# A change to a kernel

A Trainium2 kernel in raw Bass. Each change is traced through the code before it is run; then its result is given, and at the end why.

## The inputs

The reference program's inputs, by name, type and shape:

~~~text
x: float32 [2, 1024, 256]
ctx_1024: float32 [2, 77, 256]
L0_attn_ln_w: float32 [256]
L0_attn_ln_b: float32 [256]
L0_attn_in_proj_w: float32 [1160, 256]
L0_attn_conv_w: float32 [640, 1, 4]
L0_attn_conv_b: float32 [640]
L0_attn_dt_bias: float32 [8]
L0_attn_A_log: float32 [8]
L0_attn_D_skip: float32 [8]
L0_attn_norm_w: float32 [512]
L0_attn_out_proj_w: float32 [256, 512]
L0_ffn_gate_w: float32 [64, 256]
L0_ffn_gate_b: float32 [64]
L0_ffn_w1: float32 [64, 176, 256]
L0_ffn_w2: float32 [64, 256, 176]
L0_ffn_w3: float32 [64, 176, 256]
L0_ffn_ws1: float32 [352, 256]
L0_ffn_ws2: float32 [256, 352]
L0_ffn_ws3: float32 [352, 256]
~~~

## The kernel

This version passes the check below. Parts that the changes do not touch are left out, as marked.

~~~python
from contextlib import ExitStack
import numpy as np
import concourse.bass as bass
from concourse import mybir
F32 = mybir.dt.float32
I32 = mybir.dt.int32
U32 = mybir.dt.uint32
BF16 = mybir.dt.bfloat16
ALU = mybir.AluOpType
ACT = mybir.ActivationFunctionType
AX = mybir.AxisListType
P = 128
TOKENS, D = 2048, 256
SEQ = 1024
KD = D // P
TILES = 4
GROUP = TILES * P
GROUPS = TOKENS // GROUP
INNER, STATE, HEADS, HEAD = 512, 64, 8, 64
CONV_DIM, TAPS = INNER + 2 * STATE, 4
CB = CONV_DIM // P
PROJ = 2 * INNER + 2 * STATE + HEADS
CTX = 77
EXPERTS, TOP, CAP, FF = 64, 6, 128, 176
# ... lines 25 to 27 left out
RING, BUF = 8, 4
FIRST, DEEP = TOP, 6
# ... lines 30 to 32 left out
LAST = GROUPS - 1
# ... lines 34 to 39 left out
C_ID, C_LE, C_LT, C_ONE, C_IOTA, C_TOK, C_CARRY, C_PART, C_KEY = 0, 128, 256, 384, 512, 576, 592, 596, 600
C_ALL = C_KEY + EXPERTS
KEY = 2 * EXPERTS * CAP
def constants():
# ... lines 44 to 49 left out
    c[:, C_IOTA:C_IOTA + EXPERTS] = np.arange(EXPERTS)[None, :]
    c[:, C_TOK:C_TOK + TOKENS // P] = i[:, None] + P * np.arange(TOKENS // P)[None, :]
    c[:, C_CARRY:C_CARRY + GROUPS] = (np.arange(GROUPS) * GROUP % SEQ != 0)[None, :]
# ... lines 53 to 62 stand in the diff
    def of(self, g, k=None):
        return (g * self.per + (self.per if k is None else k)) * self.unit
# ... lines 65 to 76 stand in the diff
    TH = TILES * HEADS
    FILLS = 2 * TILES + 2 * TILES + 1
    LIST = FIRST + EXPERTS + RING
    FULL_GROUPS = 2
    SAFE = FULL_GROUPS * GROUP
    with ExitStack() as ctx:
        def sb(name, shape, dt=F32):
            return ctx.enter_context(nc.sbuf_tensor(name, shape, dt))
        def signal(name, per, unit=1, ahead=0):
            return Signal(nc, ctx, name, per, unit, ahead)
        bank = [ctx.enter_context(nc.psum_tensor(f"bank{i}", [P, 512], F32)) for i in range(8)]
        A, B, C, DD = bank[0:2], bank[2:4], bank[4:6], bank[6:8]
        cs = sb("cs", [P, C_ALL])
        ident, le, lt, ones = (cs[:, c:c + P] for c in (C_ID, C_LE, C_LT, C_ONE))
# ... lines 91 to 97 stand in the diff
        conv_b_s = sb("conv_b_s", [P, CB])
        rows8_s = sb("rows8_s", [P, 3, HEADS])
        neg_a = sb("neg_a", [P, HEADS])
        norm_w_s = sb("norm_w_s", [P, INNER // P])
        w_out_s = sb("w_out_s", [P, INNER // P, D])
        gate_s = sb("gate_s", [P, KD, EXPERTS])
# ... lines 104 to 125 left out
        a_s = sb("a_s", [P, TILES, HEADS])
# ... lines 127 to 129 left out
        cum = sb("cum", [P, TILES, HEADS])
        to_end = sb("to_end", [P, TILES, HEADS])
# ... lines 132 to 140 stand in the diff
        state = sb("state", [2 * STATE, TILES + 1, WIDE])
# ... lines 142 to 163 left out
        counts = sb("counts", [P, TILES + 1, EXPERTS], BF16)
# ... lines 165 to 170 left out
        e_num = sb("e_num", [EXPERTS, 6])
        e_hot = sb("e_hot", [EXPERTS, EXPERTS])
        f_hot = sb("f_hot", [EXPERTS, FIRST])
        e_blank = sb("e_blank", [1, RING])
        e_list_i = sb("e_list_i", [1, LIST + 1], I32)
# ... lines 176 to 193 left out
        yo = over(zs, 0, [P, RING, D])
        def up_weights(q, k, n):
            lo = k * W_UP + n * P
            return w_ring[q][:, lo:lo + (P if n < 2 else W_UP - 2 * P)]
# ... lines 198 to 204 stand in the diff
        s_second = signal("s_second", TILES, 16)
# ... lines 206 to 221 left out
        s_z = signal("s_z", TILES)
# ... lines 223 to 236 left out
        s_xs = signal("s_xs", TILES)
        s_btok = signal("s_btok", 1)
# ... lines 239 to 250 stand in the diff
        m_y = signal("m_y", TILES)
# ... lines 252 to 255 left out
        s_yoff = signal("s_yoff", TILES * HEADS)
# ... lines 257 to 285 left out
        s_elg = signal("s_elg", TILES)
# ... lines 287 to 293 left out
        m_rank = signal("m_rank", TILES)
        s_fits = signal("s_fits", 2 * TILES)
# ... lines 296 to 306 left out
        m_cnt = signal("m_cnt", 3)
        s_elist = signal("s_elist", 5)
# ... lines 309 to 332 left out
        def half_bank(banks, t):
            return banks[t // 2][:, t % 2 * D:(t % 2 + 1) * D]
        def score(t):
            return C[t // 2][:, t % 2 * P:t % 2 * P + CTX]
# ... lines 337 to 343 stand in the diff
            for g in range(LAST):
                scan(g)
                tail_and_front(g, g + 1)
            finale(LAST)
        def turned(g, t):
            return (DD if g == LAST and t < 2 else B)[t % 2]
# ... lines 350 to 353 left out
        def pair_end(t):
            return t // 2 * 2 + 2
# ... lines 356 to 362 left out
            def of(self, sig, back=0):
                n = self.j + 1 - back
                return n * sig.per * sig.unit if self.turn is None else (self.turn * RING + n) * (sig.per * sig.unit)
# ... lines 366 to 392 left out
        def number_of(engine, at, top, least=0):
            return engine.value_load(e_list_i[0:1, at], min_val=least, max_val=top)
        @block.sync
        def _(sp):
# ... lines 397 to 403 left out
            sp.dma_start(cs[:], cst).then_inc(s_const.sem, 16)
# ... lines 405 to 411 stand in the diff
            sp.dma_start(ws3_s[:], ws3).then_inc(s_shared.sem, 16)
            for n, (lo, hi) in enumerate(SB):
                sp.dma_start(ws2_s[0:hi - lo, n, :], ws2[lo:hi, :]).then_inc(s_shared.sem, 16)
            def fill_rows(lo, hi):
                sp.dma_start(rows_dram[lo * CAP:hi * CAP].rearrange("(n p) w -> p n w", p=P),
                             blank[:].unsqueeze(1).to_broadcast([P, hi - lo, ROW])).then_inc(s_table.sem, 16)
            def fill_sum(lo, hi):
                sp.dma_start(acc[lo * P:hi * P].rearrange("(n p) d -> p n d", p=P),
                             blank[:, 0:D].unsqueeze(1).to_broadcast([P, hi - lo, D])).then_inc(s_second.sem, 16)
            def move_c(g):
                sp.wait_ge(s_conv.sem, s_conv.of(g))
                if g:
                    sp.wait_ge(m_g.sem, m_g.of(g - 1))
# ... lines 425 to 430 stand in the diff
            def scan(g):
                if g:
# ... lines 433 to 435 left out
                sp.dma_start(ctx_s[:], ctx_in[g]).then_inc(ctx_loaded.sem, 16)
                sp.dma_start(ctx_t_s[:], ctx_t[g]).then_inc(ctx_loaded.sem, 16)
                if g:
# ... lines 439 to 452 stand in the diff
                if g == 0:
# ... lines 454 to 460 left out
                if g == 1:
# ... lines 462 to 468 stand in the diff
            def entry(at):
# ... lines 470 to 477 left out
            sp.wait_ge(m_y.sem, m_y.of(LAST))
            for q in range(FIRST):
                load_expert(q, full[q])
            sp.wait_ge(t_yg.sem, t_yg.of(LAST))
# ... lines 482 to 529 left out
        def _(pool):
# ... lines 531 to 621 left out
            def add_early(step):
                rows, index, b = yo[:, step.slot(), :], tab_s[:, step.slot(), :], step.odd()
# ... lines 624 to 671 left out
            def add_rows(step):
                rows, index, b = yo[:, step.slot(-1), :], tab_s[:, step.slot(-1), :], step.odd(-1)
# ... lines 674 to 695 left out
        def _(act):
            act.wait_ge(s_early.sem, s_early.of(0))
            act.activation(neg_a[:], rows8_s[:, 1, :], ACT.Exp).then_inc(s_exp_a.sem, 1)
            def channels(g):
                for t in range(TILES):
# ... lines 701 to 703 left out
                    for k in range(KD):
                        ins = act.activation(xnt[:, k, t * P:(t + 1) * P], DD[t % 2][:, k * P:(k + 1) * P],
# ... lines 706 to 711 left out
            def raw_x(g, c):
# ... lines 713 to 715 left out
                if g and c == 0:
                    act.wait_ge(m_y.sem, m_y.of(g - 1))
# ... lines 718 to 720 left out
                act.activation(conv[:, c, :], DD[c % 2][:], ACT.Identity,
# ... lines 722 to 724 left out
                act.activation(conv[:, c, :], conv[:, c, :], ACT.Silu).then_inc(s_conv.sem, 1)
# ... lines 726 to 737 stand in the diff
                act.activation(b_tok[:].rearrange("p t n -> p (t n)"), C[0][:, 0:TILES * STATE], ACT.Copy).then_inc(s_btok.sem, 1)
            def front(g):
# ... lines 740 to 744 left out
                conv_act(g, 1)
# ... lines 746 to 752 stand in the diff
                act.activation(e_cum[:].rearrange(flat), cum[:].rearrange(flat), ACT.Exp).then_inc(s_ecum.sem, 1)
                act.activation(e_end[:].rearrange(flat), to_end[:].rearrange(flat), ACT.Exp).then_inc(s_ecum.sem, 1)
                for half in range(2):
                    side = slice(half * STATE, (half + 1) * STATE)
# ... lines 757 to 767 stand in the diff
                        act.wait_ge(s_drop.sem, s_drop.of(g, 2 * t + half + 1))
                        pair = m_s[:, t, half * (HEADS // 2):(half + 1) * (HEADS // 2), :]
                        act.activation(pair, pair, ACT.Exp, scale=-1.0).then_inc(s_decay.sem, 1)
# ... lines 771 to 823 left out
            def tail_and_front(g, f):
# ... lines 825 to 836 left out
                conv_act(f, 2)
# ... lines 838 to 846 stand in the diff
                if step.needs(4 - ahead):
                    act.wait_ge(m_h.sem, step.of(m_h, 4 - ahead))
                act.activation(xb_t[:, step.buf(ahead)].rearrange("p k c -> p (k c)"), turned_rows(step, ahead)[:, 0:D],
# ... lines 850 to 898 left out
        def _(dve):
# ... lines 900 to 959 left out
            def dt_after(g):
                dve.wait_ge(s_u.sem, s_u.of(g))
                dve.tensor_scalar(dt_den[:], dt_u[:], 2.0, None, ALU.add).then_inc(s_sq.sem, 1)
                dve.wait_ge(s_sq.sem, s_sq.of(g, 1))
                dve.reciprocal(dt_den[:], dt_den[:]).then_inc(s_sq.sem, 1)
                dve.wait_ge(s_sq.sem, s_sq.of(g, 2))
                dve.tensor_tensor(dt_s[:], dt_u[:], dt_den[:], ALU.mult).then_inc(s_sq.sem, 1)
                dve.wait_ge(s_sq.sem, s_sq.of(g, 3))
                dve.tensor_tensor(dt_q[:], dt_s[:], dt_s[:], ALU.mult).then_inc(s_sq.sem, 1)
                dve.wait_ge(s_sq.sem, s_sq.of(g))
                dve.tensor_scalar(dt_p[:], dt_q[:], ATANH[0], None, ALU.mult).then_inc(s_poly.sem, 1)
                for n, c in enumerate(ATANH[1:]):
                    dve.wait_ge(s_poly.sem, s_poly.of(g, n + 1))
                    dve.scalar_tensor_tensor(out=dt_p[:], in0=dt_p[:], scalar=c, in1=dt_q[:],
                                             op0=ALU.add, op1=ALU.mult).then_inc(s_poly.sem, 1)
                dve.wait_ge(s_poly.sem, s_poly.of(g, len(ATANH)))
                dve.scalar_tensor_tensor(out=dt_p[:], in0=dt_p[:], scalar=1.0, in1=dt_s[:],
                                         op0=ALU.add, op1=ALU.mult).then_inc(s_poly.sem, 1)
                dve.wait_ge(s_poly.sem, s_poly.of(g))
                dve.wait_ge(s_dtv.sem, s_dtv.of(g))
                dve.scalar_tensor_tensor(out=dt[:].rearrange(flat), in0=dt_p[:], scalar=2.0,
                                         in1=dt_relu[:], op0=ALU.mult, op1=ALU.add).then_inc(s_dt.sem, 1)
                dve.wait_ge(s_dt.sem, s_dt.of(g, 1))
                if g == 0:
                    dve.wait_ge(s_wout.sem, s_wout.of(0))
                dve.tensor_tensor(a_s[:], dt[:], neg_a[:].unsqueeze(1).to_broadcast([P, TILES, HEADS]),
                                  ALU.mult).then_inc(s_dt.sem, 1)
# ... lines 987 to 993 left out
            def front(g):
# ... lines 995 to 999 left out
                dve.wait_ge(s_weights.sem, s_weights.of(0))
# ... lines 1001 to 1005 left out
                dve.tensor_copy(lt_b[:], lt).then_inc(s_small.sem, 1)
                dve.tensor_copy(ones_b[:], ones).then_inc(s_small.sem, 1)
# ... lines 1008 to 1010 left out
                first_apply(1)
# ... lines 1012 to 1039 stand in the diff
                if g * GROUP % SEQ == 0:
                    dve.memset(state[:, 0, :], 0.0).then_inc(s_state.sem, 1)
# ... lines 1042 to 1044 left out
                dve.tensor_tensor(gm[:], C[0][:].rearrange("p (t l) -> p t l", t=TILES),
                                  le.unsqueeze(1).to_broadcast([P, TILES, P]), ALU.mult).then_inc(s_gm.sem, 1)
                dve.wait_ge(s_gm.sem, s_gm.of(g))
                inputs(g)
            def masked_decay(g, t):
                dve.wait_ge(s_decay.sem, s_decay.of(g, 2 * t + 2))
                dve.tensor_tensor(m_s[:, t], m_s[:, t],
                                  gm[:, t, :].unsqueeze(1).to_broadcast([P, HEADS, P]), ALU.mult).then_inc(s_m.sem, 1)
# ... lines 1053 to 1143 left out
            def choose(g, tiles=ALL):
# ... lines 1145 to 1167 left out
                if tiles[0] == 0:
                    if g:
                        dve.wait_ge(s_counts.sem, s_counts.of(g - 1))
                    dve.tensor_copy(counts[:, 0, :], counts[:, TILES, :]).then_inc(s_counts.sem, 1)
                for t in tiles:
                    dve.wait_ge(s_chosen.sem, s_chosen.of(g, t + 1))
                    dve.wait_ge(s_counts.sem, s_counts.of(g, t + 1))
                    dve.tensor_tensor(counts[:, t + 1, :], counts[:, t, :], chosen[:, t, :], ALU.add).then_inc(s_counts.sem, 1)
            def shared_mult(g, n):
# ... lines 1177 to 1179 left out
                dve.tensor_tensor(hs[0:hi - lo, n, :], shared_banks(g, n)[1][0:hi - lo, :], hs[0:hi - lo, n, :],
# ... lines 1181 to 1188 stand in the diff
                                             in1=cs[:, C_KEY:C_KEY + EXPERTS], op0=ALU.mult, op1=ALU.add).then_inc(s_fits.sem, 1)
                for t in tiles:
                    dve.wait_ge(s_fits.sem, s_fits.of(g, 2 * t + 2))
# ... lines 1192 to 1195 left out
                for t in tiles:
                    dve.wait_ge(s_order.sem, s_order.of(g, t + 1))
                    dve.tensor_scalar(slot_i[:, g % 2, t, :], top_key[:, t, :], -1.0, float(KEY), ALU.mult, ALU.add).then_inc(s_slot.sem, 1)
# ... lines 1199 to 1205 left out
            active, e_rank = e_num[:, 1:2], e_num[:, 2:3]
            is_full, f_rank, is_early = e_num[:, 3:4], e_num[:, 4:5], e_num[:, 5:6]
            def full_flags():
                dve.wait_ge(m_full.sem, m_full.of(0, 1))
                dve.tensor_scalar(is_full, C[1][0:EXPERTS, 0:1], float(CAP), None, ALU.is_ge).then_inc(s_full.sem, 1)
            def full_order():
                dve.wait_ge(m_full.sem, m_full.of(0, 2))
                dve.tensor_copy(f_rank, C[1][0:EXPERTS, 1:2]).then_inc(s_full.sem, 1)
                dve.wait_ge(s_full.sem, s_full.of(0, 2))
                dve.tensor_scalar(is_early, f_rank, float(FIRST), is_full, ALU.is_lt, ALU.mult).then_inc(s_full.sem, 1)
                dve.tensor_scalar(f_hot[:], cs[0:EXPERTS, C_IOTA:C_IOTA + FIRST], f_rank, is_full,
                                  ALU.is_equal, ALU.mult).then_inc(s_full.sem, 1)
            def full_list():
                dve.wait_ge(m_full.sem, m_full.of(0, 3))
                dve.tensor_scalar(e_list_i[:, 0:FIRST], C[1][0:1, 0:FIRST], float(EXPERTS), None, ALU.add).then_inc(s_full.sem, 1)
# ... lines 1221 to 1238 stand in the diff
                conv_taps(f, 0)
# ... lines 1240 to 1245 left out
                dt_before(f)
# ... lines 1247 to 1266 stand in the diff
                dve.wait_ge(xb_in[q].sem, step.round(xb_in[q]))
                dve.tensor_copy(weight[:, q:q + 1], xb[q][:, bass.ds(e + D, 1)]).then_inc(s_wt.sem, 1)
# ... lines 1269 to 1360 left out
            dve.wait_ge(s_elist.sem, s_elist.of(0))
# ... lines 1362 to 1364 left out
        def _(pe):
            def blocks(src, dst, n):
                for k in range(n):
                    ins = pe.transpose(dst[:, k * P:(k + 1) * P], src[:, k * P:(k + 1) * P], ident)
                return ins
            def turn_in(g):
                if g == 0:
                    pe.wait_ge(s_const.sem, s_const.of(0))
# ... lines 1373 to 1379 stand in the diff
            def project_z(g, tiles=range(TILES)):
                if g == 0:
                    pe.wait_ge(s_weights.sem, s_weights.of(0))
                for t in tiles:
# ... lines 1384 to 1387 left out
                    if t >= 2:
                        pe.wait_ge(s_z.sem, s_z.of(g, t - 1))
                    for k in range(KD):
                        ins = pe.matmul(DD[t % 2][:], xnt[:, k, t * P:(t + 1) * P], w_in_s[:, k, 0:INNER],
                                        start=(k == 0), stop=(k == KD - 1))
                    ins.then_inc(m_z.sem, 1)
            def project_x(g, c):
# ... lines 1395 to 1400 left out
                for k in range(KD):
                    ins = pe.matmul(DD[c % 2][:], w_in_s[:, k, INNER + c * P:INNER + (c + 1) * P],
                                    xnt[:, k, :], start=(k == 0), stop=(k == KD - 1))
                ins.then_inc(m_x.sem, 1)
            def project_dt(g):
                pe.wait_ge(s_raw.sem, s_raw.of(g, CB - 1))
                for t in range(TILES):
                    for k in range(KD):
# ... lines 1409 to 1424 stand in the diff
                for t in range(TILES):
                    ins = pe.transpose(C[0][:, t * STATE:(t + 1) * STATE], conv[0:STATE, CB - 1, t * P:(t + 1) * P],
                                       ident[0:STATE, 0:STATE])
                ins.then_inc(t_b.sem, 1)
            def front(g):
                turn_in(g)
                for c in range(CB):
# ... lines 1432 to 1464 stand in the diff
                    pe.wait_ge(s_hs.sem, s_hs.of(g - 1))
                if t:
                    pe.wait_ge(s_yoff.sem, s_yoff.of(g, HEADS * t))
                for half, c_rows in enumerate((c_t[:, t * P:(t + 1) * P], conv[STATE:P, CB - 1, t * P:(t + 1) * P])):
                    pe.matmul(half_bank(A[half:half + 1], t % 2), c_rows, state[half * STATE:(half + 1) * STATE, t, :],
                              start=True, stop=True).then_inc(m_off.sem, 1)
            def new_state(g, t):
# ... lines 1472 to 1476 left out
                for half in range(2):
                    pe.matmul(C[1][half * STATE:(half + 1) * STATE, 0:WIDE], b_tok[:, t, :],
                              xdec[:, t, half * WIDE:(half + 1) * WIDE], start=True, stop=True).then_inc(m_state.sem, 1)
            def heads_out(g, t):
# ... lines 1481 to 1486 left out
                for h in range(HEADS):
                    ins = pe.matmul(B[t % 2][:, h * HEAD:(h + 1) * HEAD], m_s[:, t, h, :],
# ... lines 1489 to 1502 stand in the diff
                    if t == TILES - 2:
                        turn_in(g + 1)
# ... lines 1505 to 1511 stand in the diff
            def project_out(g, t):
# ... lines 1513 to 1517 left out
                for k in range(INNER // P):
                    ins = pe.matmul(half_bank(A, t), yg_t[:, t % 2, k, :], w_out_s[:, k, :],
                                    start=(k == 0), stop=(k == INNER // P - 1))
                ins.then_inc(m_out.sem, 1)
# ... lines 1522 to 1532 left out
            def attention_score(g, t):
# ... lines 1534 to 1544 left out
                for k in range(KD):
                    ins = pe.matmul(score(t), xl_t[:, t % 2, k, :], ctx_t_s[:, k, :],
# ... lines 1547 to 1572 left out
            def logits(g, tiles=ALL):
                for t in tiles:
                    pe.wait_ge(s_xft.sem, s_xft.of(g, t + 1))
                    for k in range(KD):
                        ins = pe.matmul(logit(t), xf_t[:, k, t * P:(t + 1) * P], gate_s[:, k, :],
                                        start=(k == 0), stop=(k == KD - 1))
                    ins.then_inc(m_lg.sem, 1)
            def shared_in(g, n):
# ... lines 1581 to 1588 left out
                for k in range(KD):
                    ins = pe.matmul(into[0][0:hi - lo, :], ws1_s[:, k, lo:hi], xf_t[:, k, :],
                                    start=(k == 0), stop=(k == KD - 1))
                ins.then_inc(m_s1.sem, 1)
                if n >= back:
                    pe.wait_ge(s_hm.sem, s_hm.of(g, n + 1 - back))
                for k in range(KD):
                    ins = pe.matmul(into[1][0:hi - lo, :], ws3_s[:, k, lo:hi], xf_t[:, k, :],
                                    start=(k == 0), stop=(k == KD - 1))
                ins.then_inc(m_s3.sem, 1)
            def ranks(g, tiles=ALL):
                if g == 0:
                    pe.wait_ge(s_small.sem, s_small.of(0))
                for t in tiles:
                    pe.wait_ge(s_chosen.sem, s_chosen.of(g, t + 1))
# ... lines 1604 to 1609 stand in the diff
            def shared_out(g, tiles):
                if g:
                    pe.wait_ge(s_hm.sem, s_hm.of(g))
                if g:
                    pe.wait_ge(s_fits.sem, s_fits.of(g))
                pe.wait_ge(s_gm.sem, s_gm.of(min(g + 1, GROUPS - 1)))
                if tiles[0]:
                    pe.wait_ge(s_o.sem, s_o.of(g, tiles[0]))
                for t in tiles:
                    for n, (lo, hi) in enumerate(SB):
                        ins = pe.matmul(half_bank(C, t % 2), hs[0:hi - lo, n, t * P:(t + 1) * P],
                                        ws2_s[0:hi - lo, n, :], start=(n == 0), stop=(n == len(SB) - 1))
                    ins.then_inc(m_sh.sem, 1)
            def tail_and_front(g, f):
# ... lines 1624 to 1631 left out
                project_z(f)
# ... lines 1633 to 1643 stand in the diff
                if step.needs(back - ahead):
                    pe.wait_ge(s_xbt.sem, step.of(s_xbt, back - ahead))
                to = turned_rows(step, ahead)
                for k in range(KD):
                    ins = pe.transpose(to[:, k * P:(k + 1) * P], xb[q][:, k * P:(k + 1) * P], ident)
                ins.then_inc(t_xb.sem, 1)
            def up(step):
# ... lines 1651 to 1655 left out
                for n in range(3):
                    for k in range(KD):
                        w = up_weights(q, k, n)
                        ins = pe.matmul(B[b][0:w.shape[1], n * P:(n + 1) * P], w, xb_t[:, step.buf(), k, :],
# ... lines 1660 to 1677 left out
            def count_full():
                pe.matmul(C[1][0:EXPERTS, 0:1], counts[:, 0, :], ones_b[:, 0:1], start=True, stop=True).then_inc(m_full.sem, 1)
            def order_full():
                pe.wait_ge(s_full.sem, s_full.of(0, 1))
                pe.matmul(C[1][0:EXPERTS, 1:2], lt[0:EXPERTS, 0:EXPERTS], e_num[:, 3:4], start=True, stop=True).then_inc(m_full.sem, 1)
            def list_full():
                pe.wait_ge(s_full.sem, s_full.of(0, 4))
# ... lines 1685 to 1710 stand in the diff
                inter(g, 3)
# ... lines 1712 to 1771 left out
            pe.wait_ge(s_o.sem, s_o.of(LAST))
            pe.wait_ge(s_elist.sem, s_elist.of(0))
            n_active = number_of(pe, slice(LIST, LIST + 1), FIRST + EXPERTS, FIRST)
            steps(pe, n_active, step_matmuls)
# ... lines 1776 to 1782 stand in the diff
        return np.ascontiguousarray(np.asarray(a))
    def on_partitions(a):
        a = np.asarray(a)
        return lay(np.swapaxes(a.reshape((a.shape[0] // P, P) + a.shape[1:]), 0, 1))
    ctx_rows = np.asarray(ctx_1024)
    of_group = np.arange(GROUPS) * GROUP // SEQ
    w1, w3, w2 = (np.asarray(w).transpose(0, 2, 1) for w in (L0_ffn_w1, L0_ffn_w3, L0_ffn_w2))
    gap = np.zeros((EXPERTS, D, P // 2 - TAIL), w1.dtype)
    w_up = np.concatenate([w1[:, :, 0:P], w3[:, :, 0:P], w1[:, :, P:], gap, w3[:, :, P:]], axis=2)
    w_up = w_up.reshape(EXPERTS, KD, P, W_UP).transpose(0, 2, 1, 3).reshape(EXPERTS, P, KD * W_UP)
    def and_blank(a):
        return lay(np.concatenate([a, np.zeros_like(a[0:1])]))
# ... lines 1795 to 1801 stand in the diff
        "conv_b": on_partitions(L0_attn_conv_b),
        "rows8": lay(np.broadcast_to(np.stack([np.asarray(a) for a in (L0_attn_dt_bias, L0_attn_A_log, L0_attn_D_skip)])[None],
                                     (P, 3, HEADS))),
        "norm_w": on_partitions(L0_attn_norm_w),
        "w_out": on_partitions(np.asarray(L0_attn_out_proj_w).T),
# ... lines 1807 to 1823 left out
~~~

## The check

Each version is built for the chip and then run in the instruction-level simulator with its race detector on. The run must end, and the outputs must be finite and agree with the reference within bounds. A version can fail by a data race, a semaphore race, a deadlock, NaN or inf, wrong values, a read of memory that it has not written, or a refusal by the build. The simulator fills memory that was never written with NaN and refuses most reads of bytes that still belong to an earlier tile.

## Change 1, to the kernel above

~~~diff
--- before.py
+++ after.py
@@ -53,10 +53,6 @@
     c[:, C_PART] = i - EXPERTS
     c[:, C_KEY:C_KEY + EXPERTS] = KEY - CAP * np.arange(EXPERTS)[None, :]
     return c
-def row_pickers():
-    r = np.arange(3 * TILES * HEADS) % (TILES * HEADS)
-    pick = r[:, None] == np.arange(TILES * HEADS)[None, :]
-    return np.ascontiguousarray(np.broadcast_to(pick[:, :, None], (len(r), TILES * HEADS, P)))
 class Signal:
     def __init__(self, nc, ctx, name, per, unit=1, ahead=0):
         self.sem, self.per, self.unit, self.ahead = ctx.enter_context(nc.semaphore(name)), per, unit, ahead
@@ -65,12 +61,13 @@
     def turn(self, i, k=None):
         k = self.per if k is None else k
         return i * (self.per * self.unit) + (k + self.ahead) * self.unit
-def decoder_layer(nc, x, cst, picks, lnwb, w_in, conv_w, conv_b, rows8, norm_w, w_out, ctx_in, ctx_t,
+def decoder_layer(nc, x, cst, lnwb, w_in, conv_w, conv_b, rows8, norm_w, w_out, ctx_in, ctx_t,
                   gate_t, gate_b, w_main, w_tail, ws1, ws3, ws2, out):
     ROW = D + EXPERTS + 1
     TOK = ROW - 1
     rows_dram = nc.dram_tensor("expert_rows", ((EXPERTS + 1) * CAP, ROW), F32, kind="Internal").ap()
     acc = nc.dram_tensor("second_sum", (TOKENS, D), F32, kind="Internal").ap()
+    sums_dram = nc.dram_tensor("decay_sums", (GROUPS, TILES, HEADS, P), F32, kind="Internal").ap()
     rows_v = rows_dram.rearrange("(e c) w -> e c w", c=CAP)
     x_v = x.rearrange("(g t p) d -> g p t d", p=P, t=TILES)
     out_v = out.rearrange("(g t p) d -> g p t d", p=P, t=TILES)
@@ -91,7 +88,6 @@
         iota = cs[:, C_IOTA:C_IOTA + EXPERTS]
         lt_b = sb("lt_b", [P, P], BF16)
         ones_b = sb("ones_b", [P, P], BF16)
-        pick_s = sb("pick_s", [3 * TH, TH, P], BF16)
         lnwb_s = sb("lnwb_s", [P, 2, KD])
         w_in_s = sb("w_in_s", [P, KD, PROJ])
         conv_w_s = sb("conv_w_s", [P, CB, TAPS])
@@ -132,9 +128,7 @@
         e_cum = sb("e_cum", [P, TILES, HEADS])
         e_end = sb("e_end", [P, TILES, HEADS])
         e_tot = sb("e_tot", [P, TILES, HALF])
-        cum_parts = sb("cum_parts", [3 * TH, P], BF16)
-        cum_mid = sb("cum_mid", [TH, P], BF16)
-        cum_rest = sb("cum_rest", [TH, 2, P])
+        cum_row = sb("cum_row", [TH, P])
         xdec = sb("xdec", [P, TILES, INNER])
         gm = sb("gm", [P, TILES, P])
         m_s = sb("m_s", [P, TILES, HEADS, P])
@@ -198,7 +192,7 @@
         s_const = signal("s_const", 1, 16)
         s_early = signal("s_early", 4, 16)
         s_w_in = signal("s_w_in", 1, 16)
-        s_weights = signal("s_weights", 5, 16)
+        s_weights = signal("s_weights", 4, 16)
         s_shared = signal("s_shared", 5, 16)
         s_blank = signal("s_blank", 2)
         s_table = signal("s_table", FILLS, 16)
@@ -239,12 +233,13 @@
         s_xdt = signal("s_xdt", TILES)
         m_cum = signal("m_cum", 3)
         s_cum = signal("s_cum", 2)
-        s_parts = signal("s_parts", 6)
+        s_row = signal("s_row", 1)
+        row_out = signal("row_out", 1, 16)
+        rows_in_m = [signal(f"rows_in_m{t}", 1, 16) for t in range(TILES)]
         s_ecum = signal("s_ecum", 4)
         s_xdec = signal("s_xdec", TILES)
         m_g = signal("m_g", 1)
         s_gm = signal("s_gm", 1)
-        m_rows = signal("m_rows", 2 * TILES)
         s_drop = signal("s_drop", 2 * TILES)
         s_decay = signal("s_decay", 2 * TILES)
         s_m = signal("s_m", TILES)
@@ -337,7 +332,7 @@
         def logit(t):
             return C[t // 2][:, t % 2 * EXPERTS:(t % 2 + 1) * EXPERTS]
         def rank(t):
-            return C[t // 2][:, D + t % 2 * EXPERTS:D + (t % 2 + 1) * EXPERTS]
+            return C[0][:, D + t * EXPERTS:D + (t + 1) * EXPERTS]
         ALL, PAIRS = range(TILES), (range(0, 2), range(2, 4))
         def rounds(front, scan, tail_and_front, finale):
             front(0)
@@ -405,7 +400,7 @@
             for dst, src in ((lnwb_s, lnwb), (rows8_s, rows8), (conv_w_s, conv_w), (conv_b_s, conv_b)):
                 sp.dma_start(dst[:], src).then_inc(s_early.sem, 16)
             sp.dma_start(w_in_s[:], w_in).then_inc(s_w_in.sem, 16)
-            for dst, src in ((pick_s, picks), (norm_w_s, norm_w), (w_out_s, w_out), (gate_s, gate_t),
+            for dst, src in ((norm_w_s, norm_w), (w_out_s, w_out), (gate_s, gate_t),
                              (gate_b_s, gate_b)):
                 sp.dma_start(dst[:], src).then_inc(s_weights.sem, 16)
             sp.dma_start(ws1_s[:], ws1).then_inc(s_shared.sem, 16)
@@ -425,6 +420,15 @@
                 if g:
                     sp.wait_ge(m_off.sem, m_off.of(g - 1))
                 sp.dma_start(c_t[:], conv[STATE:P, CB - 1, :]).then_inc(c_moved.sem, 16)
+            def spread_rows(g, tiles):
+                if tiles[0] == 0:
+                    sp.wait_ge(s_row.sem, s_row.of(g))
+                    sp.dma_start(sums_dram[g].rearrange("t h l -> (t h) l"), cum_row[:]).then_inc(row_out.sem, 16)
+                    if g:
+                        sp.wait_ge(m_y.sem, m_y.of(g - 1))
+                    sp.wait_ge(row_out.sem, row_out.of(g))
+                for t in tiles:
+                    sp.dma_start(m_s[:, t], sums_dram[g, t].unsqueeze(0).to_broadcast([P, HEADS, P])).then_inc(rows_in_m[t].sem, 16)
             def store_out(g):
                 sp.wait_ge(s_o.sem, s_o.of(g))
                 sp.dma_start(out_v[g], o_s[:]).then_inc(o_out.sem, 16)
@@ -439,14 +443,16 @@
                     store_out(g - 1)
                 if g == 0:
                     for t in range(TILES):
-                        sp.wait_ge(m_rows.sem, m_rows.of(g, 2 * t + 2))
+                        sp.wait_ge(s_decay.sem, s_decay.of(g, 2 * t + 2))
                         fill_rows(8 * t, 8 * t + 4)
                         sp.wait_ge(m_y.sem, m_y.of(g, t + 1))
                         fill_rows(8 * t + 4, 8 * t + 8)
             def front(g):
                 load_x(1)
                 sp.wait_ge(s_blank.sem, s_blank.of(0))
+                spread_rows(g, range(0, 1))
                 move_c(g)
+                spread_rows(g, range(1, TILES))
             def tail_and_front(g, f):
                 if g + 2 < GROUPS:
                     load_x(g + 2)
@@ -462,7 +468,9 @@
                     for t in range(TILES):
                         sp.wait_ge(m_att.sem, m_att.of(g, t + 1))
                         fill_sum(4 * t, 4 * t + 4)
+                spread_rows(f, range(0, 1))
                 move_c(f)
+                spread_rows(f, range(1, TILES))
             def finale(g):
                 scan(g)
             rounds(front, scan, tail_and_front, finale)
@@ -726,12 +734,13 @@
             def small_exp(g):
                 act.wait_ge(s_dtv.sem, s_dtv.of(g, 2))
                 act.activation(dt_u[:], dt_abs[:], ACT.Exp, scale=-1.0).then_inc(s_u.sem, 1)
-            def token_major(g):
+            def rows_of_x(g):
                 for t in range(TILES):
                     act.wait_ge(t_x.sem, t_x.of(g, t + 1))
                     if g and t == 0:
                         act.wait_ge(s_xdt.sem, s_xdt.of(g - 1))
                     act.activation(xs[:, t, :], DD[t % 2][:], ACT.Copy).then_inc(s_xs.sem, 1)
+            def rows_of_b(g):
                 act.wait_ge(t_b.sem, t_b.of(g))
                 if g:
                     act.wait_ge(m_state.sem, m_state.of(g - 1))
@@ -746,7 +755,8 @@
                 gate_z(g)
                 for c in range(2, CB):
                     conv_act(g, c)
-                token_major(g)
+                rows_of_x(g)
+                rows_of_b(g)
             def scan(g):
                 act.wait_ge(s_cum.sem, s_cum.of(g))
                 act.wait_ge(m_cum.sem, m_cum.of(g))
@@ -757,11 +767,11 @@
                     total = C[1][side, TH:2 * TH].rearrange("p (t h) -> p t h", h=HEADS)
                     act.activation(e_tot[side], total[:, :, half * HALF:(half + 1) * HALF], ACT.Exp).then_inc(s_ecum.sem, 1)
                 for t in range(TILES):
+                    act.wait_ge(rows_in_m[t].sem, rows_in_m[t].of(g))
                     for half in range(2):
-                        act.wait_ge(m_rows.sem, m_rows.of(g, 2 * t + half + 1))
                         for j in range(HEADS // 2):
                             h = half * (HEADS // 2) + j
-                            ins = act.activation(m_s[:, t, h, :], DD[half][:, j * P:(j + 1) * P], ACT.Relu,
+                            ins = act.activation(m_s[:, t, h, :], m_s[:, t, h, :], ACT.Relu,
                                                  scale=-1.0, bias=cum[:, t, h:h + 1])
                         ins.then_inc(s_drop.sem, 1)
                     for half in range(2):
@@ -838,9 +848,10 @@
                 shared_act(g, 0)
                 conv_act(f, 3)
                 shared_act(g, 1)
+                rows_of_x(f)
                 conv_act(f, 4)
                 shared_act(g, 2)
-                token_major(f)
+                rows_of_b(f)
             def rows_out(step, ahead):
                 back = 1 - ahead
                 act.wait_ge(t_xb.sem, step.of(t_xb, -ahead))
@@ -1012,28 +1023,20 @@
                 dt_before(g)
                 conv_taps(g, 2)
                 conv_taps(g, 3)
+                dt_after(g)
                 conv_taps(g, 4)
-                dt_after(g)
                 scan_in(g)
             def scan_in(g):
                 dve.wait_ge(m_cum.sem, m_cum.of(g))
                 if g:
-                    dve.wait_ge(m_rows.sem, m_rows.of(g - 1))
-                rows = C[1][0:TH, 2 * TH:2 * TH + P]
-                dve.tensor_copy(cum_parts[0:TH, :], rows).then_inc(s_parts.sem, 1)
+                    dve.wait_ge(row_out.sem, row_out.of(g - 1))
+                dve.tensor_copy(cum_row[:], C[1][0:TH, 2 * TH:2 * TH + P]).then_inc(s_row.sem, 1)
+                if g:
+                    dve.wait_ge(s_drop.sem, s_drop.of(g - 1))
                 dve.tensor_copy(cum[:].rearrange(flat), C[1][:, 0:TH]).then_inc(s_cum.sem, 1)
-                dve.wait_ge(s_parts.sem, s_parts.of(g, 1))
-                dve.tensor_tensor(cum_rest[:, 0, :], rows, cum_parts[0:TH, :], ALU.subtract).then_inc(s_parts.sem, 1)
                 dve.wait_ge(s_cum.sem, s_cum.of(g, 1))
                 dve.tensor_tensor(to_end[:].rearrange(flat), C[1][:, TH:2 * TH], cum[:].rearrange(flat),
                                   ALU.subtract).then_inc(s_cum.sem, 1)
-                dve.wait_ge(s_parts.sem, s_parts.of(g, 2))
-                dve.tensor_copy(cum_mid[:], cum_rest[:, 0, :]).then_inc(s_parts.sem, 1)
-                dve.wait_ge(s_parts.sem, s_parts.of(g, 3))
-                dve.tensor_tensor(cum_rest[:, 1, :], cum_rest[:, 0, :], cum_mid[:], ALU.subtract).then_inc(s_parts.sem, 1)
-                dve.tensor_copy(cum_parts[TH:2 * TH, :], cum_mid[:]).then_inc(s_parts.sem, 1)
-                dve.wait_ge(s_parts.sem, s_parts.of(g, 4))
-                dve.tensor_copy(cum_parts[2 * TH:3 * TH, :], cum_rest[:, 1, :]).then_inc(s_parts.sem, 1)
             def scan_start(g):
                 if g:
                     dve.wait_ge(s_state.sem, s_state.of(g - 1))
@@ -1181,8 +1184,8 @@
                                   ALU.mult).then_inc(s_hm.sem, 1)
             def place(g, tiles=ALL):
                 for t in tiles:
-                    if t % 2 == 0:
-                        dve.wait_ge(m_rank.sem, m_rank.of(g, pair_end(t)))
+                    if t == tiles[0]:
+                        dve.wait_ge(m_rank.sem, m_rank.of(g, tiles[-1] + 1))
                     dve.scalar_tensor_tensor(out=fits[:, t, :], in0=rank(t), scalar=float(CAP),
                                              in1=chosen[:, t, :], op0=ALU.is_lt, op1=ALU.mult).then_inc(s_fits.sem, 1)
                     dve.scalar_tensor_tensor(out=key[:, t, :], in0=rank(t), scalar=-1.0,
@@ -1221,18 +1224,18 @@
             def first_counts():
                 dve.wait_ge(m_cnt.sem, m_cnt.of(0, 1))
                 dve.wait_ge(s_full.sem, s_full.of(0, 3))
-                dve.tensor_scalar(active, C[0][0:EXPERTS, 0:1], 1.0, is_early, ALU.min, ALU.subtract).then_inc(s_elist.sem, 1)
+                dve.tensor_scalar(active, C[1][0:EXPERTS, 0:1], 1.0, is_early, ALU.min, ALU.subtract).then_inc(s_elist.sem, 1)
             def active_order():
                 dve.wait_ge(m_cnt.sem, m_cnt.of(0, 2))
-                dve.tensor_copy(e_rank, C[0][0:EXPERTS, 1:2]).then_inc(s_elist.sem, 1)
+                dve.tensor_copy(e_rank, C[1][0:EXPERTS, 1:2]).then_inc(s_elist.sem, 1)
                 dve.wait_ge(s_elist.sem, s_elist.of(0, 2))
                 dve.tensor_scalar(e_hot[:], cs[0:EXPERTS, C_IOTA:C_IOTA + EXPERTS], e_rank, active,
                                   ALU.is_equal, ALU.mult).then_inc(s_elist.sem, 1)
             def active_list():
                 dve.wait_ge(m_cnt.sem, m_cnt.of(0, 3))
-                dve.tensor_scalar(e_list_i[:, FIRST:FIRST + EXPERTS], C[0][0:1, P:P + EXPERTS], float(EXPERTS), None,
+                dve.tensor_scalar(e_list_i[:, FIRST:FIRST + EXPERTS], C[1][0:1, P:P + EXPERTS], float(EXPERTS), None,
                                   ALU.add).then_inc(s_elist.sem, 1)
-                dve.tensor_scalar(e_list_i[:, LIST:], C[0][0:1, 2:3], float(FIRST), None,
+                dve.tensor_scalar(e_list_i[:, LIST:], C[1][0:1, 2:3], float(FIRST), None,
                                   ALU.add).then_inc(s_elist.sem, 1)
             def tail_and_front(g, f):
                 halo(f)
@@ -1247,20 +1250,20 @@
                 if g + 2 < GROUPS:
                     first_norm(g + 2)
                 attention_sums(g)
+                dt_after(f)
                 attention_out(g)
                 router_rows(g)
                 if g + 2 < GROUPS:
                     first_apply(g + 2)
                 conv_taps(f, 3)
                 choose_max(g)
-                dt_after(f)
                 choose(g)
+                scan_in(f)
                 shared_mult(g, 0)
                 conv_taps(f, 4)
                 shared_mult(g, 1)
                 place(g)
                 shared_mult(g, 2)
-                scan_in(f)
             def keep_weight(step, at):
                 e = number_of(dve, at, EXPERTS)
                 q = step.slot()
@@ -1373,7 +1376,7 @@
                 for t in range(TILES):
                     pe.wait_ge(s_xh.sem, s_xh.of(g, t + 1))
                     if g and t == 0:
-                        pe.wait_ge(s_drop.sem, s_drop.of(g - 1))
+                        pe.wait_ge(s_xs.sem, s_xs.of(g - 1))
                     if t >= 2:
                         pe.wait_ge(s_xnt.sem, s_xnt.of(g, t - 1))
                     blocks(xh[:, t, :], DD[t % 2], KD).then_inc(t_xh.sem, 1)
@@ -1409,16 +1412,17 @@
                         ins = pe.matmul(DD[1][:, t * HEADS:(t + 1) * HEADS], xnt[:, k, t * P:(t + 1) * P],
                                         w_in_s[:, k, PROJ - HEADS:], start=(k == 0), stop=(k == KD - 1))
                 ins.then_inc(m_dt.sem, 1)
-            def token_major(g):
-                pe.wait_ge(s_z.sem, s_z.of(g))
+            def turn_x(g):
                 for t in range(TILES):
                     if t == 0:
+                        pe.wait_ge(s_z.sem, s_z.of(g))
                         pe.wait_ge(s_conv.sem, s_conv.of(g, CB - 1))
                     if t >= 2:
                         pe.wait_ge(s_xs.sem, s_xs.of(g, t - 1))
                     for c in range(INNER // P):
                         ins = pe.transpose(DD[t % 2][:, c * P:(c + 1) * P], conv[:, c, t * P:(t + 1) * P], ident)
                     ins.then_inc(t_x.sem, 1)
+            def turn_b(g):
                 pe.wait_ge(s_conv.sem, s_conv.of(g))
                 if g:
                     pe.wait_ge(s_fits.sem, s_fits.of(g - 1))
@@ -1432,33 +1436,25 @@
                     project_x(g, c)
                 project_dt(g)
                 project_z(g)
-                token_major(g)
-                scan_in(g)
-            def scan_in(g):
+                decay_sums(g)
+                turn_x(g)
+                turn_b(g)
+                b_times_c(g)
+            def decay_sums(g):
                 pe.wait_ge(s_dt.sem, s_dt.of(g))
+                if g:
+                    pe.wait_ge(s_elg.sem, s_elg.of(g - 1))
                 a_all = a_s[:].rearrange(flat)
                 pe.matmul(C[1][:, 0:TH], le, a_all, start=True, stop=True).then_inc(m_cum.sem, 1)
                 pe.matmul(C[1][:, TH:2 * TH], ones, a_all, start=True, stop=True).then_inc(m_cum.sem, 1)
                 pe.matmul(C[1][0:TH, 2 * TH:2 * TH + P], a_all, le, start=True, stop=True).then_inc(m_cum.sem, 1)
+            def b_times_c(g):
                 pe.wait_ge(c_moved.sem, c_moved.of(g))
                 pe.wait_ge(s_btok.sem, s_btok.of(g))
                 for t in range(TILES):
                     ins = pe.matmul(C[0][:, t * P:(t + 1) * P], conv[0:STATE, CB - 1, t * P:(t + 1) * P],
                                     c_t[:, t * P:(t + 1) * P], start=True, stop=True)
                 ins.then_inc(m_g.sem, 1)
-            def rows(g, t):
-                if t == 0:
-                    pe.wait_ge(s_parts.sem, s_parts.of(g))
-                for half in range(2):
-                    if t:
-                        pe.wait_ge(s_drop.sem, s_drop.of(g, 2 * t - 1 + half))
-                    elif half == 0:
-                        pe.wait_ge(s_xs.sem, s_xs.of(g))
-                    for j in range(HEADS // 2):
-                        h = t * HEADS + half * (HEADS // 2) + j
-                        ins = pe.matmul(DD[half][:, j * P:(j + 1) * P], pick_s[:, h, :], cum_parts[:],
-                                        start=True, stop=True)
-                    ins.then_inc(m_rows.sem, 1)
             def inter(g, t):
                 pe.wait_ge(s_state.sem, s_state.of(g, t + 1))
                 if g and t == 0:
@@ -1489,14 +1485,9 @@
                                     xdt[:, t, h * HEAD:(h + 1) * HEAD], start=(h == 0), stop=(h == HEADS - 1))
                 ins.then_inc(m_y.sem, 1)
             def scan(g):
-                rows(g, 0)
                 for t in range(TILES):
                     inter(g, t)
-                    if t == 0:
-                        rows(g, 1)
                     new_state(g, t)
-                    if t + 2 < TILES:
-                        rows(g, t + 2)
                     if t % 2 and g:
                         shared_out(g - 1, (t - 1, t))
                     heads_out(g, t)
@@ -1505,7 +1496,7 @@
             def turn_yg(g, t):
                 pe.wait_ge(s_yg.sem, s_yg.of(g, t + 1))
                 if g == LAST:
-                    pe.wait_ge(s_drop.sem, s_drop.of(g))
+                    pe.wait_ge(s_xs.sem, s_xs.of(g))
                 elif t < 2:
                     pe.wait_ge(s_ysum.sem, s_ysum.of(g, min(t + 3, TILES)))
                 blocks(yg[:, t, :], turned(g, t), INNER // P).then_inc(t_yg.sem, 1)
@@ -1604,6 +1595,8 @@
                     pe.wait_ge(s_counts.sem, s_counts.of(g, t + 1))
                     if t % 2 == 0:
                         pe.wait_ge(s_elg.sem, s_elg.of(g, pair_end(t)))
+                    if g == LAST and t == 2:
+                        pe.wait_ge(s_fits.sem, s_fits.of(g, 2 * t))
                     pe.matmul(rank(t), lt_b[:], chosen[:, t, :], start=True, stop=False)
                     pe.matmul(rank(t), ones_b[:], counts[:, t, :],
                               start=False, stop=True).then_inc(m_rank.sem, 1)
@@ -1633,11 +1626,13 @@
                 turn_xf(g)
                 logits(g)
                 shared_in(g, 0)
+                decay_sums(f)
                 shared_in(g, 1)
+                turn_x(f)
                 ranks(g)
                 shared_in(g, 2)
-                token_major(f)
-                scan_in(f)
+                turn_b(f)
+                b_times_c(f)
             def rows_in(step, ahead):
                 q, back = step.slot(ahead), 1 if step.early(ahead) else 2
                 pe.wait_ge(xb_in[q].sem, step.round(xb_in[q], ahead))
@@ -1685,26 +1680,21 @@
                 pe.matmul(C[1][0:1, 0:FIRST], cs[0:EXPERTS, C_PART:C_PART + 1], f_hot[:], start=True, stop=True).then_inc(m_full.sem, 1)
             def count_all(g):
                 pe.wait_ge(s_counts.sem, s_counts.of(g))
-                pe.wait_ge(s_fits.sem, s_fits.of(g, TILES))
-                pe.matmul(C[0][0:EXPERTS, 0:1], counts[:, TILES, :], ones_b[:, 0:1], start=True, stop=True).then_inc(m_cnt.sem, 1)
+                pe.wait_ge(s_elg.sem, s_elg.of(g))
+                pe.matmul(C[1][0:EXPERTS, 0:1], counts[:, TILES, :], ones_b[:, 0:1], start=True, stop=True).then_inc(m_cnt.sem, 1)
             def order_active():
                 pe.wait_ge(s_elist.sem, s_elist.of(0, 1))
-                pe.matmul(C[0][0:EXPERTS, 1:2], lt[0:EXPERTS, 0:EXPERTS], e_num[:, 1:2], start=True, stop=True).then_inc(m_cnt.sem, 1)
+                pe.matmul(C[1][0:EXPERTS, 1:2], lt[0:EXPERTS, 0:EXPERTS], e_num[:, 1:2], start=True, stop=True).then_inc(m_cnt.sem, 1)
             def list_active():
                 pe.wait_ge(s_elist.sem, s_elist.of(0, 3))
-                pe.matmul(C[0][0:1, P:P + EXPERTS], cs[0:EXPERTS, C_PART:C_PART + 1], e_hot[:], start=True, stop=True)
-                pe.matmul(C[0][0:1, 2:3], ones[0:EXPERTS, 0:1], e_num[:, 1:2], start=True, stop=True).then_inc(m_cnt.sem, 1)
+                pe.matmul(C[1][0:1, P:P + EXPERTS], cs[0:EXPERTS, C_PART:C_PART + 1], e_hot[:], start=True, stop=True)
+                pe.matmul(C[1][0:1, 2:3], ones[0:EXPERTS, 0:1], e_num[:, 1:2], start=True, stop=True).then_inc(m_cnt.sem, 1)
             def finale(g):
                 early, late = PAIRS
                 step = [Step(None, j) for j in range(FIRST)]
-                rows(g, 0)
                 for t in (0, 1, 2):
                     inter(g, t)
-                    if t == 0:
-                        rows(g, 1)
                     new_state(g, t)
-                    if t + 2 < TILES:
-                        rows(g, t + 2)
                     if t == 1:
                         shared_out(g - 1, early)
                     heads_out(g, t)
@@ -1776,7 +1766,6 @@
 def kernel(x, ctx_1024, L0_attn_ln_w, L0_attn_ln_b, L0_attn_in_proj_w, L0_attn_conv_w, L0_attn_conv_b,
            L0_attn_dt_bias, L0_attn_A_log, L0_attn_D_skip, L0_attn_norm_w, L0_attn_out_proj_w, L0_ffn_gate_w,
            L0_ffn_gate_b, L0_ffn_w1, L0_ffn_w2, L0_ffn_w3, L0_ffn_ws1, L0_ffn_ws2, L0_ffn_ws3):
-    import ml_dtypes
     import concourse.bacc as _bacc
     from concourse.bass_utils import run_bass_kernel_spmd as _run
     def lay(a):
@@ -1795,7 +1784,6 @@
     arrays = {
         "x": lay(np.asarray(x).reshape(TOKENS, D)),
         "cst": constants(),
-        "picks": row_pickers().astype(ml_dtypes.bfloat16),
         "lnwb": lay(np.stack([on_partitions(L0_attn_ln_w), on_partitions(L0_attn_ln_b)], axis=1)),
         "w_in": on_partitions(np.asarray(L0_attn_in_proj_w).T),
         "conv_w": on_partitions(np.asarray(L0_attn_conv_w)[:, 0, :]),
~~~

### Trace

1. The hunks, in order.
- `row_pickers`, `picks`, `pick_s` go; DRAM `sums_dram` [GROUPS, 4, 8, 128] comes.
- `cum_parts`, `cum_mid`, `cum_rest` become `cum_row` [32, 128] fp32; `s_weights` goes from 5 to 4.
- `s_parts` and `m_rows` go; `s_row`, `row_out` and four `rows_in_m[t]` come.
- `rank(t)` lies wholly in C[0], columns 256 + 64t.
- SP gains `spread_rows` around `move_c`; its fill waits use `s_decay`.
- ACT splits `token_major` and runs Relu in place on `m_s`.
- DVE shortens and moves `scan_in`, moves `dt_after`, changes the `place` wait, and reads the active list from C[1].
- PE splits `scan_in` and `token_major`, drops `rows`, replaces `s_drop` waits by `s_xs`, guards late ranks and moves the counts to C[1].

2. Loads. The tuple now has norm_w, w_out, gate and gate_b: four DMAs of 16. `s_weights.of(0)` is 4*16 = 64. The count agrees. Every printed user of `pick_s`, `cum_parts`, `m_rows` and `s_parts` is removed. SBUF shrinks: `pick_s` alone was 32*128*2 = 8192 bytes a partition. Semaphores grow by 6 − 2 = 4; the total is not printed.

3. Values. `a_all` is [128, 32], so `C[1][0:TH, 64:192]` is 32 rows by 128 tokens, row t*8+h. `cum_row` copies it in fp32, `"t h l -> (t h) l"` stores it, and `sums_dram[g, t]` is broadcast to [128, 8, 128]. `m_s[:, t, h, :]` then holds the row for head h in every partition. Relu with scale −1 and bias `cum[:, t, h]` is the former expression, without the split into bf16 parts.

4. Is the DRAM round trip ordered? The skill's DMA page says two DMAs on one queue are not ordered and the full semaphore must be awaited. SP waits `row_out.of(g)`, 16 for g=0, 32 for g=1, 64 for g=3, before the first read back. Tiles 1 to 3 are issued later on the same SP stream, past that wait. Each group has its own DRAM block.

5. Can a semaphore count come from two DMAs? `rows_in_m[t]` gets one DMA a group; the next is issued after `m_y.of(g-1)`, which needs the previous data consumed. `row_out` gets its second only after `s_row.of(1)`, and DVE waits `row_out.of(0)` before making it. No mixed count results.

6. Overwrites. `m_s` for f is written after `m_y.of(f-1)`, so the matmuls have read it. `cum_row` is guarded by `row_out.of(g-1)`. `cum` is still read by ACT as a bias: `s_drop.of(g-1)` stands before its copy. `to_end` was read by ACT before those drops. Whether another tail buffer overlays `m_s` lies in left-out lines.

7. ACT drops. `rows_in_m[t].of(g)` precedes both halves of tile t, and each Exp waits `s_drop.of(g, 2t+half+1)`. For t=3, half=1 that is drop 8 of 8.

8. DD lifetime. Drops no longer read DD; its last reader in the front is the `xs` copy. `turn_in` for group g waits `s_xs.of(g-1)`, and `turn_yg` in LAST waits `s_xs.of(g)`. In `turn_x(f)`, t=0 waits `s_z.of(f)`, and t=2,3 wait `s_xs` 1 and 2. Could `shared_in(g, 2)` use DD, now after `turn_x`? `shared_banks` is not printed, but the old `token_major(f)` began right after it with only `s_z` and `s_conv` waits; neither would release a bank read by `shared_mult(g, 2)`. `inter` waiting on `s_hs` points to A as a shared bank.

9. C[1]. `decay_sums(f)` writes columns 0:192 and waits `s_elg.of(g)`, so all logits are read. Nothing printed before `new_state(f, 0)` writes C[1] again, because ranks moved to C[0]. DVE reads it in `scan_in`; ACT reads it after `s_cum.of(g)`, behind the DVE reads. The DVE copies precede that increment on its FIFO queue.

10. Removed waits. `rows(g, 0)` carried `s_parts`, and `rows(g, 1)` carried `s_drop`, which lay behind ACT's `e_tot` reads of C[1]. Is `new_state(g, 0)` now too early? Its wait lines are left out, five of them, with room for `s_ecum`. The DVE side is covered through `xdec`, made after `e_end`, itself after `s_cum`. The ACT side rests on unseen lines. B banks: `heads_out` consumes `m_s` multiplied by DVE after `shared_mult(g, 2)` in queue order. `inter(f, 0)` waits `s_hs` and `s_state`.

11. C[0]. Ranks use columns 256:512. t=0 waits `s_elg` 2, so the logits of C[0] are read. For g<LAST all ranks are written, then `place` waits `m_rank.of(g, 4)`: no DVE read meets a PE write. In LAST, early `place` waits m_rank 2, and rank 2 waits `s_fits.of(g, 4)`, exactly the two early tiles' increments. `turn_b(f)` waits `s_fits.of(g)` in full, and `shared_out(LAST)` waits all eight, so it follows every rank.

12. Count in C[1]. `count_all` waits `s_elg.of(g)` and `s_counts.of(g)`. Columns 0, 1, 2 and 128:192 are disjoint where they coexist. `full_list` also reads C[1]; its place in the DVE finale is left out. The later matmuls wait `s_elist` 1 and 3, behind each DVE read. `first_counts` no longer reads the bank that late ranks write.

13. Cycles in the tail. PE: shared 0, decay, shared 1, turn_x, ranks, shared 2, turn_b. DVE: dt_after, conv_taps 3, choose, scan_in, mult 0, taps 4, mult 1, place, mult 2. ACT: shared 0, conv 3, shared 1, rows_of_x, conv 4, shared 2, rows_of_b. `decay_sums` needs `s_dt`, earlier on DVE. `scan_in` needs it after shared 0. `turn_x` needs `s_conv` 4, from conv 3 after taps 3. `rows_of_x` follows shared act 1, fed by shared 1. `place` needs ranks, whose PE predecessors need conv 3 and `xs`. Nothing closes a loop. `dt_after(f)` before `attention_out` needs `small_exp(f)` on ACT before the router work; that ACT line is left out.

14. SP. `spread_rows(f, 0)` needs `s_row(f)`, which does not need `c_moved`; `b_times_c` comes later on PE. In scan(0), `s_decay.of(0, 2t+2)` comes from ACT without any later SP work. No cycle.

15. Weighing. Every printed lifetime closes. Among the open places are the hidden waits of `new_state`, the ACT position of `small_exp`, and any overlay on `m_s`. The riskiest new access is the DMA into `m_s`, closed by `sp.wait_ge(m_y.sem, m_y.of(g - 1))` and `sp.wait_ge(row_out.sem, row_out.of(g))`. A pass is expected; a data race on C[1] or `m_s` is the next likeliest result.

Verdict before the run: it passes the check (chance of passing: 77 in 100).

### Result

The version passed the check.

## Why change 1 passed

A near version failed with a data race:

~~~text
PsumBankConflict: PSUM bank conflict (core 0): DVE READ(bank4) and the earlier PE WRITE(bank4) both use PSUM bank 4, partitions 0-31, and nothing orders them: the earlier instruction is PE instruction #850 and engine DVE is only synchronized with PE instructions through #849.
Prior Instruction I-6490 :  PE Matmult wait:S[s_fits]>=28 out=[dt.float32@bank4_set:[[512, 64], [1, 1]]] in=[dt.bfloat16@ones_b_set:[[128, 128], [1, 1]], dt.bfloat16@counts_set+256:[[320, 128], [1, 64]]] start_tensor_calc=True stop_tensor_calc=True tile_size=(128, 64) tile_position=(0, 0)  update:S[m_cnt]++1
[cut]
~~~

From that version to this one:

~~~diff
--- before.py
+++ after.py
@@ -1225,8 +1225,8 @@
                 dve.wait_ge(m_cnt.sem, m_cnt.of(0, 1))
                 dve.wait_ge(s_full.sem, s_full.of(0, 3))
-                dve.tensor_scalar(active, C[0][0:EXPERTS, 0:1], 1.0, is_early, ALU.min, ALU.subtract).then_inc(s_elist.sem, 1)
+                dve.tensor_scalar(active, C[1][0:EXPERTS, 0:1], 1.0, is_early, ALU.min, ALU.subtract).then_inc(s_elist.sem, 1)
             def active_order():
                 dve.wait_ge(m_cnt.sem, m_cnt.of(0, 2))
-                dve.tensor_copy(e_rank, C[0][0:EXPERTS, 1:2]).then_inc(s_elist.sem, 1)
+                dve.tensor_copy(e_rank, C[1][0:EXPERTS, 1:2]).then_inc(s_elist.sem, 1)
                 dve.wait_ge(s_elist.sem, s_elist.of(0, 2))
                 dve.tensor_scalar(e_hot[:], cs[0:EXPERTS, C_IOTA:C_IOTA + EXPERTS], e_rank, active,
@@ -1234,7 +1234,7 @@
             def active_list():
                 dve.wait_ge(m_cnt.sem, m_cnt.of(0, 3))
-                dve.tensor_scalar(e_list_i[:, FIRST:FIRST + EXPERTS], C[0][0:1, P:P + EXPERTS], float(EXPERTS), None,
+                dve.tensor_scalar(e_list_i[:, FIRST:FIRST + EXPERTS], C[1][0:1, P:P + EXPERTS], float(EXPERTS), None,
                                   ALU.add).then_inc(s_elist.sem, 1)
-                dve.tensor_scalar(e_list_i[:, LIST:], C[0][0:1, 2:3], float(FIRST), None,
+                dve.tensor_scalar(e_list_i[:, LIST:], C[1][0:1, 2:3], float(FIRST), None,
                                   ALU.add).then_inc(s_elist.sem, 1)
             def tail_and_front(g, f):
@@ -1681,13 +1681,13 @@
             def count_all(g):
                 pe.wait_ge(s_counts.sem, s_counts.of(g))
-                pe.wait_ge(s_fits.sem, s_fits.of(g, TILES))
-                pe.matmul(C[0][0:EXPERTS, 0:1], counts[:, TILES, :], ones_b[:, 0:1], start=True, stop=True).then_inc(m_cnt.sem, 1)
+                pe.wait_ge(s_elg.sem, s_elg.of(g))
+                pe.matmul(C[1][0:EXPERTS, 0:1], counts[:, TILES, :], ones_b[:, 0:1], start=True, stop=True).then_inc(m_cnt.sem, 1)
             def order_active():
                 pe.wait_ge(s_elist.sem, s_elist.of(0, 1))
-                pe.matmul(C[0][0:EXPERTS, 1:2], lt[0:EXPERTS, 0:EXPERTS], e_num[:, 1:2], start=True, stop=True).then_inc(m_cnt.sem, 1)
+                pe.matmul(C[1][0:EXPERTS, 1:2], lt[0:EXPERTS, 0:EXPERTS], e_num[:, 1:2], start=True, stop=True).then_inc(m_cnt.sem, 1)
             def list_active():
                 pe.wait_ge(s_elist.sem, s_elist.of(0, 3))
-                pe.matmul(C[0][0:1, P:P + EXPERTS], cs[0:EXPERTS, C_PART:C_PART + 1], e_hot[:], start=True, stop=True)
-                pe.matmul(C[0][0:1, 2:3], ones[0:EXPERTS, 0:1], e_num[:, 1:2], start=True, stop=True).then_inc(m_cnt.sem, 1)
+                pe.matmul(C[1][0:1, P:P + EXPERTS], cs[0:EXPERTS, C_PART:C_PART + 1], e_hot[:], start=True, stop=True)
+                pe.matmul(C[1][0:1, 2:3], ones[0:EXPERTS, 0:1], e_num[:, 1:2], start=True, stop=True).then_inc(m_cnt.sem, 1)
             def finale(g):
                 early, late = PAIRS
~~~

The tightest place is the bank that holds the expert counts in the last group. The change puts every `rank(t)` into C[0], so late `place` reads C[0] on DVE.

The near version still had `count_all` write `C[0][0:EXPERTS, 0:1]`, behind `s_fits.of(g, TILES)`. With 8 increments a group that is 3*8 + 4 = 28, the `wait:S[s_fits]>=28` of the message. It covers only the early tiles. Late `place` waits for `m_rank`, which puts it behind the rank matmuls but not behind the count: DVE was "only synchronized with PE instructions through #849", and the write was #850. The message does not name the DVE instruction; a late `place` read of `rank(2)` or `rank(3)` is likely.

The columns differ, but the rule in the message and on the Trainium skill's PSUM page goes by bank and partition quadrant. In the kernel before the change, late ranks lay in C[1], so the C[0] count after the early reads was safe.

Here the count goes to `C[1]` behind `pe.wait_ge(s_elg.sem, s_elg.of(g))`, so the last logits have been read and late `place` uses the other bank. The late rank writes in C[0] are held from the early reads by `pe.wait_ge(s_fits.sem, s_fits.of(g, 2 * t))`.

The trace in hindsight. The forecast was right. Steps 11 and 12 decided it: the ranks in C[0] are ordered by `m_rank` and `s_fits`, and the count in C[1] by `s_elg` and `s_elist`. Step 12 came near the real risk but named the read by `first_counts` against late ranks, not the count write against late `place`; step 15 ranked the DMA into `m_s` higher. Steps 6, 8, 10, 12 and 13 left points on unprinted lines: an overlay on `m_s`, `shared_banks`, the waits of `new_state`, the place of `full_list` and that of `small_exp`. The pass shows that none of them fails in the simulator; it settles nothing about the chip.

To carry over. When a result moves to another PSUM bank, list every other engine's access to the old and new banks between its write and its last read, disjoint columns included, and recount which tiles each existing wait covers.
